# A change to a kernel

A Trainium2 kernel in raw Bass. Each change is traced through the code before it is run; then its result is given, and at the end why.

## The inputs

From the reference program:

~~~python
kernel_name = 'mk_hybrid_d1_jaxref_r4_6f4303'
~~~

The reference program's inputs, by name, type and shape:

~~~text
L0_attn_a_x: float32 [2, 2048, 256]
L0_attn_a_Wk: float32 [256, 256]
L0_attn_a_Wv: float32 [256, 256]
L0_attn_a_Wq: float32 [256, 256]
L0_attn_a_Wout: float32 [256, 256]
L0_attn_a_W0: float32 [256, 256]
L0_attn_a_W1: float32 [256, 256]
L0_attn_a_Wg_decay: float32 [1, 256]
L0_attn_a_bg_decay: float32 [1]
L0_attn_a_Wg_lr: float32 [1, 256]
L0_attn_a_bg_lr: float32 [1]
L0_attn_a_Wg_mom: float32 [1, 256]
L0_attn_a_bg_mom: float32 [1]
L0_attn_b_W_dq: float32 [256, 64]
L0_attn_b_W_uq: float32 [64, 256]
L0_attn_b_W_dkv: float32 [256, 64]
L0_attn_b_W_uk: float32 [64, 256]
L0_attn_b_W_uv: float32 [64, 256]
L0_attn_b_W_o: float32 [256, 256]
L0_ffn_gamma: float32 [256]
L0_ffn_beta: float32 [256]
L0_ffn_w_q: float32 [2048, 256]
L0_ffn_keys: float32 [8, 64, 2, 128]
L0_ffn_key_in: float32 [4096, 256]
L0_ffn_key_out: float32 [4096, 256]
~~~

## The kernel

This version passes the check below. Parts that the changes do not touch are left out, as marked.

~~~python
from contextlib import ExitStack
import concourse.bass as bass
from concourse import mybir
F32, F16, BF16 = mybir.dt.float32, mybir.dt.float16, mybir.dt.bfloat16
U16 = mybir.dt.uint16
ALU, ACT, AX = mybir.AluOpType, mybir.ActivationFunctionType, mybir.AxisListType
P = 128
D = 256
DH = D // P
BATCH, SEQ = 2, 2048
T = BATCH * SEQ
BLK = 512
BT = BLK // P
NBLK = T // BLK
# ... lines 15 to 17 left out
ONE = 1
class Chain:
    def __init__(self, eng, sem, base=0):
        self.eng, self.sem, self.base, self.n = eng, sem, base, 0
# ... lines 22 to 35 left out
NY, AHEAD = 3, 3
XT_IN_AT = 13
NH, NK, KD, TOPK = 8, 64, 128, 8
# ... lines 39 to 50 left out
class FeatureNorm:
    LEAD = 5
    def __init__(self, nc, sem, ctx, tag, xt_dram, ident):
        def sb(name, shape, dt=F32):
            return ctx.enter_context(nc.sbuf_tensor(tag + "ln_" + name, shape, dt))
        self.nc, self.xt_dram, self.ident = nc, xt_dram, ident
        self.y = [sb(f"y{i}", [P, BT, D]) for i in range(NY)]
        self.xln, self.xt = ([sb(f"{n}{u}", [P, BT, D]) for u in range(2)] for n in ("xln", "xt"))
        self.xt = [x[:].rearrange("p t d -> p (t d)").rearrange("p (h b) -> p h b", h=DH) for x in self.xt]
        self.stats, self.mv = ([sb(f"{n}{u}", [P, BT, w]) for u in range(2)] for n, w in (("stats", 6), ("mv", 2)))
        self.var_eps, self.rstd = ([sb(f"{n}{u}", [P, BT]) for u in range(2)] for n in ("var_eps", "rstd"))
        self.tmp, self.gate = sb("tmp", [P, BT]), sb("gate", [P, 1])
        self.bn_st = sb("bn_st", [P, DH, NBLK, 6])
        self.pxt = [ctx.enter_context(nc.psum_tensor(f"{tag}ln_pxt{u}", [P, DH, BLK], F32)) for u in range(2)]
        self.y_ready, self.steps = sem(tag + "ln_y_ready"), sem(tag + "ln_steps")
        self.y_stored = [sem(f"{tag}ln_y_stored{i}") for i in range(NY)]
        self.xt_stored = [sem(f"{tag}ln_xt_stored{u}") for u in range(2)]
        self.var_ready, self.root_ready = sem(tag + "ln_var_ready"), sem(tag + "ln_root_ready")
        self.xln_ready, self.xt_ready = sem(tag + "ln_xln_ready"), sem(tag + "ln_xt_ready")
        self.xt_copied, self.counted = sem(tag + "ln_xt_copied"), sem(tag + "ln_counted")
# ... lines 71 to 151 left out
class AttentionAhead:
    WEIGHTS_AT = 2
    def __init__(self, sem, tag, rows, first_w, second_w, W_dq, W_dkv, W_uq, W_uk, W_uv):
        self.rows = rows
        self.up = {"q": first_w[:, 0, :], "k": first_w[:, 1, :], "v": second_w[:, 0, :]}
        self.down = second_w[:, 1, :].rearrange("p (h c) -> p h c", h=DH)
        self.parameters = W_dq, W_dkv, W_uq, W_uk, W_uv
        self.x_loaded, self.var_ready, self.root_ready, self.up_zero, self.weights_loaded = (sem(tag + "en_" + n) for n in (
            "x_loaded", "var_ready", "root_ready", "up_zero", "weights_loaded"))
# ... lines 161 to 168 left out
def product_key_memory(nc, sem, tag, stage, x_dram, y_dram, xt_dram, ident, weights, gamma, beta, ahead=None):
    with ExitStack() as ctx:
        def sb(name, shape, dt=F32):
            return ctx.enter_context(nc.sbuf_tensor(tag + name, shape, dt))
# ... lines 173 to 178 left out
        with ExitStack() as first:
            def fb(name, shape, dt=F32):
                return first.enter_context(nc.sbuf_tensor(tag + name, shape, dt))
# ... lines 182 to 212 left out
        routed_experts(nc, sem, tag, x_dram, y_dram, xt_dram, ident, xt_in, wct, kin_t, kout, scale, shift,
                       xt_loaded, hidden, ahead)
def routed_experts(nc, sem, tag, x_dram, y_dram, xt_dram, ident, xt_in, wct, kin_t, kout, scale, shift, xt_loaded,
                   hidden, ahead):
    with ExitStack() as ctx:
        def sb(name, shape, dt=F32):
            return ctx.enter_context(nc.sbuf_tensor(tag + name, shape, dt))
        def pb(name, shape):
            return ctx.enter_context(nc.psum_tensor(tag + name, shape, F32))
# ... lines 222 to 276 left out
        PAIRS = ((0, 0), (0, 1), (1, 0))
        assert NG == 2 * NS
        def above(eng, s, value):
            if not isinstance(value, int) or value > 0:
                eng.wait_ge(s, ONE + value)
# ... lines 282 to 289 left out
        block = ctx.enter_context(nc.Block())
        @block.gpsimd
        def _(pool):
            nc.gpsimd.iota(rank_iota[:], pattern=[[1, TOPK], [0, TOPK]], base=0, channel_multiplier=0,
                           allow_small_or_imprecise_dtypes=True).then_inc(iota_ready, 1)
            nc.gpsimd.iota(y_iota[:], pattern=[[1, P], [0, PAIR]], base=0, channel_multiplier=0,
                           allow_small_or_imprecise_dtypes=True).then_inc(iota_ready, 1)
            def split_xt(c, slot):
                pool.wait_ge(xt_copied, ONE + c + 1)
                nc.gpsimd.tensor_tensor(xt[slot][:, 1, :, :], xt_in[:], xt[slot][:, 0, :, :], ALU.subtract).then_inc(xt_lo_ready, 1)
            def split_weighted(c, slot, s):
                pool.wait_ge(hi_ready, ONE + c * NS + s + 1)
                if s + 2 < NS or s + 1 < NS and exists(c + 1):
                    pool.wait_ge(hot_ready, ONE + c * NS + s + 3)
                hi, lo = step_parts(slot, s)
                nc.gpsimd.tensor_tensor(lo, weighted[s % WR], hi, ALU.subtract).then_inc(lo_ready, 1)
            def one(c, slot):
                for s in range(NS):
                    split_weighted(c, slot, s)
                    if s == XT_AT and exists(c + 2):
                        split_xt(c + 2, slot)
            split_xt(0, 0)
            split_xt(1, 1)
            if ahead is not None:
                for n in "qkv":
                    nc.gpsimd.memset(ahead.up[n], 0.0).then_inc(ahead.up_zero, 1)
            rounds(pool, one)
# ... lines 317 to 319 left out
        def _(sp):
# ... lines 321 to 341 left out
            for m in range(len(tail_rows)):
                sp.dma_start(en_x[m], y_view[:, m * BT:(m + 1) * BT, :]).then_inc(ahead.x_loaded, 16)
# ... lines 344 to 346 left out
            if ahead is not None:
                sp.wait_ge(ahead.weights_loaded, ONE + 16 * 5)
        @block.tensor
        def _(pe):
# ... lines 351 to 435 left out
        def _(act):
# ... lines 437 to 505 left out
            for m in range(len(tail_rows)):
                act.wait_ge(ahead.var_ready, ONE + m + 1)
                nc.scalar.activation(en_rstd[m], en_var[m], ACT.Sqrt).then_inc(ahead.root_ready, 1)
        @block.vector
        def _(dve):
            PICK_STEPS = 13
            def first_maxima(c, u, sides=(0, 1)):
# ... lines 513 to 515 left out
                for side in sides:
                    for h in range(NH):
                        k0 = (side * NH + h) * NK
# ... lines 519 to 537 left out
            def first_keys(u):
                for side in range(2):
                    for h in range(NH):
                        k0 = (side * NH + h) * NK
# ... lines 542 to 667 left out
            for m in range(len(tail_rows)):
                dve.wait_ge(ahead.x_loaded, ONE + 16 * len(tail_rows))
# ... lines 670 to 676 left out
                nc.vector.tensor_scalar_add(en_var[m], en_mv[m][:, :, 1], LN_EPS).then_inc(ahead.var_ready, 1)
            for m in range(len(tail_rows)):
                dve.wait_ge(ahead.root_ready, ONE + m + 1)
# ... lines 680 to 687 left out
def memory_gradients(nc, sem, read, x_dram, xt_dram, ident, parameters, w, grad0t, feature_stats, experts, gate_w,
# ... lines 689 to 691 left out
    with ExitStack() as ctx:
        def sb(name, shape, dt=F32):
            return ctx.enter_context(nc.sbuf_tensor("mg_" + name, shape, dt))
        def ring(name, shape, n, dt=F32):
            return [sb(f"{name}{i}", shape, dt) for i in range(n)]
        def pb(name):
            return ctx.enter_context(nc.psum_tensor("mg_" + name, [P, DH * P * 2], F32))
# ... lines 699 to 713 left out
        XG, SLOTS = 4, 4
# ... lines 715 to 720 left out
        kin_loaded, kout_loaded = ([sem(f"mg_{n}{i}") for i in range(SLOTS)] for n in ("kin_loaded", "kout_loaded"))
# ... lines 722 to 739 left out
        block = ctx.enter_context(nc.Block())
        def above(eng, what, value):
            if value > 0:
                eng.wait_ge(what, ONE + value)
# ... lines 744 to 759 left out
        def _(sp):
# ... lines 761 to 767 left out
            def load_kin(j):
                above(sp, prep_taken, FIRST_KIN + DH * (j - SLOTS + 1) if j >= SLOTS else 0)
                sp.dma_start(kin[j % SLOTS][:], key_in.rearrange("(x y) d -> y x d", y=P)[:, j * XG:(j + 1) * XG, :]).then_inc(
                    kin_loaded[j % SLOTS], 16)
            def load_kout(j):
                above(sp, kout_lo, j - SLOTS + 1)
                sp.dma_start(kout[j % SLOTS][:], key_out.rearrange("(x y) d -> y x d", y=P)[:, j * XG:(j + 1) * XG, :]).then_inc(
# ... lines 775 to 817 left out
        def _(pool):
            nc.gpsimd.memset(ident[:], 0.0).then_inc(ident_zero, 1)
            pool.wait_ge(ident_zero, ONE + 1)
            nc.gpsimd.affine_select(out=ident[:], in_=ident[:], compare_op=ALU.not_equal, fill=1.0, base=0,
                                    pattern=[[-1, P]], channel_multiplier=1).then_inc(ident_ready, 1)
        @block.tensor
        def _(pe):
# ... lines 825 to 839 left out
            def prepare(n):
# ... lines 841 to 851 left out
                else:
                    i = kin_item(n)
                    j, dh = i // DH, i % DH
                    pe.wait_ge(kin_loaded[j % SLOTS], ONE + (j // SLOTS + 1) * 16)
# ... lines 856 to 945 left out
        def _(act):
# ... lines 947 to 955 left out
            def root(c):
                act.wait_ge(s["var_ready"], ONE + c + 1)
                nc.scalar.activation(rstd[c % 2][:], var_eps[c % 2][:], ACT.Sqrt).then_inc(s["root_ready"], 1)
# ... lines 959 to 967 left out
            def copy_parameters():
                for i, (_, name, bank, sign) in enumerate(turned):
                    act.wait_ge(w_turned, ONE + i + 1)
                    nc.scalar.mul(w[name][:].rearrange("p h d -> p (h d)"), bank[:], sign).then_inc(w_copied, 1)
                act.wait_ge(w_product, ONE + 1)
                nc.scalar.copy(w["W0WkT"][:].rearrange("p h d -> p (h d)"), p_errt[:]).then_inc(w_copied, 1)
            def round_kout(j):
                act.wait_ge(kout_loaded[j % SLOTS], ONE + (j // SLOTS + 1) * 16)
                nc.scalar.mul(kout_home(j, 0), kout[j % SLOTS][:], E_SCALE).then_inc(kout_hi, 1)
# ... lines 977 to 1008 left out
        def _(dve):
# ... lines 1010 to 1107 left out
class ReadInput:
    def __init__(self, nc, sem, row_slots, x_dram, xt_dram):
        self.row_slots = [row_slots[:, 2 * i:2 * i + 2, :] for i in range(AHEAD + 2)]
        self.xt = [r.rearrange("p a d -> p (a d)").rearrange("p (h t) -> p h t", h=DH) for r in self.row_slots[0:AHEAD]]
        self.x = self.row_slots[AHEAD:]
        self.xt_loaded, self.x_loaded = ([sem(f"mr_{n}{i}") for i in range(k)] for n, k in (("xt_loaded", AHEAD), ("x_loaded", 2)))
        self.rows, self.xt_dram = x_dram.rearrange("(n p) d -> p n d", p=P), xt_dram
    def load_xt(self, eng, c):
        eng.dma_start(self.xt[c % AHEAD], self.xt_dram[c, :, :, :]).then_inc(self.xt_loaded[c % AHEAD], 16)
    def load_x(self, eng, c):
        eng.dma_start(self.x[c % 2], self.rows[:, c * 2:c * 2 + 2, :]).then_inc(self.x_loaded[c % 2], 16)
def memory_read(nc, sem, norm, read, y_dram, first_w, second_w):
    with ExitStack() as ctx:
        def pair(name, shape):
            return [ctx.enter_context(nc.sbuf_tensor(f"mr_{name}{u}", shape, F32)) for u in range(2)]
# ... lines 1123 to 1129 left out
        block = ctx.enter_context(nc.Block())
        def above(eng, what, value):
            if value > 0:
                eng.wait_ge(what, ONE + value)
        @block.sync
        def _(sp):
            def load_xt(c):
                above(sp, pre_ready, c - AHEAD + 1)
                read.load_xt(sp, c)
            for c in range(NCH + norm.LEAD - 1):
                if c + AHEAD < NCH:
                    load_xt(c + AHEAD)
                if c < NCH:
                    norm.store_rows(sp, c, out_rows)
                norm.sync_step(sp, c)
            norm.wait_stored(sp)
        @block.tensor
        def _(pe):
            def pre(c):
                u = c % 2
                pe.wait_ge(xt_loaded[c % AHEAD], ONE + (c // AHEAD + 1) * 16)
# ... lines 1151 to 1173 left out
        def _(act):
            def load_x(c):
                above(act, norm.y_ready, c - 1)
                read.load_x(act, c)
            def sigmoid(c):
                act.wait_ge(pre_ready, ONE + c + 1)
                above(act, hid_ready, c - 1)
                nc.scalar.activation(sig[c % 2][:], p_pre[c % 2][:], ACT.Sigmoid).then_inc(sig_ready, 1)
            sigmoid(0)
            for c in range(NCH + norm.LEAD - 1):
                if c + 1 < NCH:
                    sigmoid(c + 1)
                norm.scalar_step(act, c)
                if c + 2 < NCH:
                    load_x(c + 2)
            norm.feature_root(act)
        @block.vector
        def _(dve):
            def hidden(c):
                dve.wait_ge(sig_ready, ONE + c + 1)
                above(dve, out_ready, c - 1)
                nc.vector.tensor_tensor(hid[c % 2][:], p_pre[c % 2][:], sig[c % 2][:], ALU.mult).then_inc(hid_ready, 1)
            def residual(c):
                dve.wait_ge(out_ready, ONE + c + 1)
                dve.wait_ge(x_loaded[c % 2], ONE + (c // 2 + 1) * 16)
                norm.wait_rows_free(dve, c)
                nc.vector.tensor_tensor(norm.rows_of(c), p_out[c % 2][:], x[c % 2], ALU.add).then_inc(norm.y_ready, 1)
            chain = Chain(dve, norm.steps)
            hidden(0)
            for c in range(NCH + norm.LEAD - 1):
                if c + 1 < NCH:
                    hidden(c + 1)
                if c < NCH:
                    residual(c)
                norm.vector_step(dve, chain, c)
            norm.feature_scales(dve)
def neural_memory(nc, sem, read, x_dram, xt_dram, ident, Wk, Wv, Wq, Wout, W0, W1, gate_w, gate_b, experts, first_w, second_w):
    with ExitStack() as ctx:
        def sb(name, shape=(P, DH, D)):
            return ctx.enter_context(nc.sbuf_tensor("nm_" + name, list(shape), F32))
# ... lines 1214 to 1216 left out
        memory_gradients(nc, sem, read, x_dram, xt_dram, ident, {"W0": W0, "Wk": Wk, "Wv": Wv, "W1": W1, "Wout": Wout}, w,
                         grad0t, feature_stats, experts, gate_w, gate_b, Wq, first_w, second_w)
AH, DK, DC = 16, 16, 64
HG = 4
NU = BATCH * AH // HG
GD = HG * DK
QT, QB, STEP = SEQ // P, SEQ // BLK, BLK // P
PAIRS = ((0, 0), (0, 1), (1, 0), (0, 2), (2, 0), (1, 1))
KS_ROWS = len(PAIRS) * DK
M_ROWS = 3
VC = DK + 1
NEG = -1e30
UNIT = sum(STEP * qb + STEP for qb in range(QB))
LOAD_AT, LOAD_EVERY = 2, 2
RING = 3
# ... lines 1232 to 1266 stand in the diff
        def pair(name, shape, dt=F32):
            return [sb(f"{name}{u}", shape, dt) for u in range(2)]
        def pb(name, shape):
            return ctx.enter_context(nc.psum_tensor("ap_" + name, shape, F32))
        XIN, EARLY = 3, len(ahead.rows)
        xln, down, up = ahead.rows, ahead.down, ahead.up
# ... lines 1273 to 1276 left out
        parts = {n: pair("parts_" + n, [P, 3, DH, BLK], BF16) for n in "qk"}
        rest = {n: pair("rest_" + n, [P, DH, CH]) for n in "qk"}
        v = pair("v", [P, AH // HG, BT, HG, VC])
        p_xt, p_v = pb("p_xt", [P, DH, CH]), pb("p_v", [P, DH, CH])
        p_c = [pb(f"p_c{u}", [P, 512]) for u in range(2)]
        p_up = {n: [pb(f"p_{n}{u}", [P, DH, CH]) for u in range(2)] for n in "qk"}
        v_ones = sem("ap_v_ones")
# ... lines 1284 to 1287 left out
        x_loaded, stored = [sem(f"ap_x_loaded{i}") for i in range(XIN)], [sem(f"ap_stored{u}") for u in range(2)]
        per = NBLK // BATCH
        STORES = 16 * 5
        scale = {"q": 0.25, "k": 1.0}
        rows = x_dram.rearrange("(n p) d -> p n d", p=P)
        block = ctx.enter_context(nc.Block())
        def part_of(name, n, part):
            return parts[name][n // 2 % 2][:, part, :, n % 2 * CH:(n % 2 + 1) * CH]
        def above(eng, what, value):
            if value > 0:
                eng.wait_ge(what, ONE + value)
        @block.sync
        def _(sp):
# ... lines 1301 to 1303 left out
            for m in range(EARLY, EARLY + XIN):
                load(m)
            for n in range(NCH):
                m = n // 2
                b, j, u = m // per, m % per, m % 2
                if n % 2 == 0 and n // 2 + XIN + EARLY < NBLK:
                    load(n // 2 + XIN + EARLY)
# ... lines 1311 to 1314 left out
                dst = v_dram[b * groups:(b + 1) * groups, :, j * BT * HG * VC:(j + 1) * BT * HG * VC].rearrange("g p c -> p g c")
                sp.dma_start(dst, v[u][:].rearrange("p g t h c -> p g (t h c)")).then_inc(stored[u], 16)
                for k, name in enumerate("qk"):
                    sp.wait_ge(s["third_" + name], ONE + n + 1)
# ... lines 1319 to 1338 stand in the diff
                above(pe, s["xln_ready"], n // 2 + 1 - EARLY)
                above(pe, s["xt_copied"], n)
                for t in range(2):
                    for h in range(DH):
                        last = nc.tensor.transpose(p_xt[:, h, t * P:(t + 1) * P],
                                                   xln[n // 2 % 2][:, n % 2 * 2 + t, h * P:(h + 1) * P], ident[:])
# ... lines 1345 to 1370 left out
        @block.scalar
        def _(act):
            def root(m):
                act.wait_ge(s["var_ready"], ONE + m + 1 - EARLY)
                nc.scalar.activation(rstd[m % 2][:], var_eps[m % 2][:], ACT.Sqrt).then_inc(s["root_ready"], 1)
            def copy_xt(n):
                act.wait_ge(s["xt_ready"], ONE + n + 1)
                above(act, s["c_ready"], n - 1)
                nc.scalar.copy(xt[n % 2][:], p_xt[:]).then_inc(s["xt_copied"], 1)
            def copy_compressed(n):
# ... lines 1381 to 1390 stand in the diff
                if n + 2 < NCH:
                    copy_xt(n + 2)
                if u == 0:
                    above(act, stored[n // 2 % 2], n // 4 * STORES)
                for name in "qk":
# ... lines 1396 to 1400 left out
                for t in range(2):
                    last = nc.scalar.copy(v[n // 2 % 2][:, :, u * 2 + t, :, 0:DK], p_v[:, t, :].rearrange("p (g h c) -> p g h c", h=HG, c=DK))
                last.then_inc(s["v_copied"], 1)
                for name in "qk":
# ... lines 1405 to 1409 left out
        def _(dve):
            chain = Chain(dve, s["ln_steps"])
            def statistics(m):
                dve.wait_ge(x_loaded[m % XIN], ONE + ((m - EARLY) // XIN + 1) * 16)
# ... lines 1414 to 1422 left out
            def normalise(m):
                dve.wait_ge(s["root_ready"], ONE + m + 1 - EARLY)
# ... lines 1425 to 1427 left out
                    last = nc.vector.tensor_scalar(xln[m % 2][:, t, :], xin[m % XIN][:, t, :], mv[m % 2][:, t, 0:1],
                                                   rstd[m % 2][:, t:t + 1], ALU.subtract, ALU.mult)
                last.then_inc(s["xln_ready"], 1)
# ... lines 1431 to 1437 stand in the diff
                    dve.wait_ge(s["first_" + name], ONE + n + 1)
                    above(dve, s["third_" + name], n - 1)
                    nc.vector.scalar_tensor_tensor(rest[name][u][:], p_up[name][u][:], scale[name], part_of(name, n, 0),
                                                   ALU.mult, ALU.subtract).then_inc(s["rest_" + name], 1)
                if ahead < NBLK:
                    if u == 0:
                        normalise(ahead)
                    else:
                        statistics(ahead)
                for name in "qk":
# ... lines 1448 to 1450 left out
def attention_plan():
    steps = [(n, qb, kt) for n in range(NU) for qb in range(QB) for kt in range(STEP * qb + STEP)]
    weight = [2 * 2 * (BLK - P * max(0, kt - STEP * qb)) + 400 for n, qb, kt in steps]
# ... lines 1454 to 1465 left out
    for k, (_, n, h, qt, kb) in enumerate(pieces):
        last_of[n * QB + qt // STEP] = k
    AHEAD = 2
# ... lines 1469 to 1472 left out
    for g in range(len(steps)):
# ... lines 1474 to 1479 left out
        while k < len(pieces) and done + cost(pieces[k]) / unit_cost / 2 < target:
            fresh.append(pieces[k])
            done += cost(pieces[k]) / unit_cost
            if k in last_of.values():
                closed.append(pieces[k][1] * QB + pieces[k][3] // STEP)
# ... lines 1485 to 1487 left out
    for b, e in enumerate(ends[:-1]):
        turns[e + 2].append(("o", b))
    for g, here in enumerate(turns):
# ... lines 1491 to 1497 stand in the diff
        def sb(name, shape, dt=F32):
# ... lines 1499 to 1525 stand in the diff
        def above(eng, what, value):
            if value > 0:
                eng.wait_ge(what, ONE + value)
        def unit_loaded(eng, n):
# ... lines 1530 to 1542 stand in the diff
                    r, which = i // 2, i % 2
                    tile, part = ((q, k)[which], PAIRS[r][which])
                    src = qk_dram[which, part, n * GD:(n + 1) * GD, :].rearrange("(h d) t -> d h t", d=DK)
                    sp.dma_start(tile[slot][r * DK:(r + 1) * DK, :, :], src).then_inc(loaded[slot], 16)
                else:
                    sp.dma_start(v[slot][:].rearrange("p t h c -> p (t h c)"), v_dram[n, :, :]).then_inc(loaded[slot], 16)
            def rows(b):
                n, qb = b // QB, b % QB
                sp.wait_ge(s["m_ready"], ONE + b + 1)
                for a in range(M_ROWS):
                    for h in range(HG):
                        dst = q[n % SLOTS][KS_ROWS + a:KS_ROWS + a + 1, h, qb * BLK:(qb + 1) * BLK].rearrange("o (x p) -> o x p", p=P)
                        sp.dma_start(dst, m_rows[h * STEP:(h + 1) * STEP, a, :]).then_inc(s["m_loaded"], 16)
            def store(b):
                n, qb = b // QB, b % QB
                sp.wait_ge(s["ao_ready"], ONE + b + 1)
# ... lines 1559 to 1571 stand in the diff
                    due = g % UNIT >= LOAD_AT and (g % UNIT - LOAD_AT) % LOAD_EVERY == 0 and i < N_LOADS
                    if m == 1:
                        due, i = g < N_LOADS, g
                    if due and m < NU:
# ... lines 1576 to 1583 left out
            for i in range(2):
                sp.wait_ge(stored[i], ONE + 16 * len(ends) // 2)
        @block.tensor
        def _(pe):
            number = 0
            def row_scores(n, h, qt, kb):
                nonlocal number
                slot, bank = n % SLOTS, p_ring[number % RING]
# ... lines 1592 to 1598 left out
                last.then_inc(s["turn_ready"], 1)
                number += 1
            def turn_maxima(b):
                nonlocal number
                above(pe, s["turn_taken"], number - (RING - 1))
                pe.wait_ge(s["row_max_ready"], ONE + b + 1)
                nc.tensor.transpose(p_ring[number % RING][:, 0:P], row_max[:], ident[:]).then_inc(s["turn_ready"], 1)
                number += 1
            def turn_output(b):
                nonlocal number
                bank = p_ring[number % RING]
# ... lines 1610 to 1613 left out
                last.then_inc(s["turn_ready"], 1)
                number += 1
            def take_turns(of_step):
                for turn in of_step:
# ... lines 1618 to 1621 left out
                    elif turn[0] == "max":
# ... lines 1623 to 1625 left out
                        if n == 0 and qt % STEP == 0 and (h, kb) == (0, 0):
                            pe.wait_ge(first_loaded[qt // STEP], ONE + 16 * 2 * len(PAIRS))
# ... lines 1628 to 1653 left out
            pe.wait_ge(s["made"], ONE + 3)
            take_turns(prologue)
            pe.wait_ge(s["ones_set"], ONE + SLOTS)
            pe.wait_ge(s["p_o_zero"], ONE + 1)
            for g in range(NST):
                if steps[g][2] == 0:
                    pe.wait_ge(s["m_loaded"], ONE + (starts.index(g) + 1) * 16 * M_ROWS * HG)
# ... lines 1661 to 1665 left out
                if g:
                    weigh_values(g - 1)
                take_turns(turns[g][b:])
            weigh_values(NST - 1)
# ... lines 1670 to 1681 stand in the diff
                for pair in range(2):
                    act.wait_ge(s["s_ready"], ONE + 2 * g + pair + 1)
                    above(act, s["pv_done"], g - 1)
                    nc.scalar.activation(prob[g % 2][:, 2 * pair:2 * pair + 2, off:BLK], p_s[pair][:, :, off:BLK],
                                         ACT.Exp).then_inc(s["prob_ready"], 1)
                if g - 1 in ends:
                    copy_out(ends.index(g - 1))
            copy_out(len(ends) - 1)
        @block.vector
        def _(dve):
            number = 0
            def take_max(piece):
                nonlocal number
                kind, n, h, qt, kb = piece
                qb, row = qt // STEP, h * STEP + qt % STEP
# ... lines 1697 to 1699 left out
                dve.wait_ge(s["turn_ready"], ONE + number + 1)
                nc.vector.reduce_max(part_max[qb][:, row, kb:kb + 1], one[:, 0:cols], axis=AX.X).then_inc(s["turn_taken"], 1)
                number += 1
            def maxima(b):
                qb = b % QB
                dve.wait_ge(s["turn_taken"], ONE + number)
                if b:
                    dve.wait_ge(s["m_ready"], ONE + b)
                nc.vector.reduce_max(row_max[:, 0:ROWS], part_max[qb][:, :, 0:qb + 1], axis=AX.X).then_inc(s["row_max_ready"], 1)
            def split_maxima(b):
                nonlocal number
                bank = p_ring[number % RING][0:ROWS, 0:P]
                dve.wait_ge(s["turn_ready"], ONE + number + 1)
                above(dve, s["m_loaded"], b * 16 * M_ROWS * HG)
                nc.vector.tensor_scalar_mul(m_rows[:, 0, :], bank, -1.0).then_inc(s["m_steps"], 1)
                dve.wait_ge(s["m_steps"], ONE + 2 * b + 1)
                nc.vector.scalar_tensor_tensor(m_rest[:], bank, -1.0, m_rows[:, 0, :], ALU.mult, ALU.subtract).then_inc(s["turn_taken"], 1)
                dve.wait_ge(s["turn_taken"], ONE + number + 1)
                nc.vector.tensor_copy(m_rows[:, 1, :], m_rest[:]).then_inc(s["m_steps"], 1)
                dve.wait_ge(s["m_steps"], ONE + 2 * b + 2)
                nc.vector.tensor_tensor(m_rows[:, 2, :], m_rest[:], m_rows[:, 1, :], ALU.subtract).then_inc(s["m_ready"], 1)
                number += 1
            def normalise(b):
                nonlocal number
                dve.wait_ge(s["turn_ready"], ONE + number + 1)
                bank = p_ring[number % RING][:].rearrange("p (t h c) -> p t h c", t=STEP, h=HG)
# ... lines 1726 to 1732 stand in the diff
                number += 1
            def take_turns(of_step):
                for turn in of_step:
                    if turn[0] == "o":
                        normalise(turn[1])
                    elif turn[0] == "m":
                        split_maxima(turn[1])
                    elif turn[0] == "r":
# ... lines 1741 to 1746 stand in the diff
                nc.vector.memset(part_max[qb][:], NEG).then_inc(s["floor_set"], 1)
            dve.wait_ge(s["row_zero"], ONE + 1)
            dve.wait_ge(s["floor_set"], ONE + QB)
            take_turns(prologue)
# ... lines 1751 to 1753 left out
def attention_output(nc, sem, norm, x_dram, y_dram, ao_dram, W_o):
    with ExitStack() as ctx:
        def pair(name, shape):
            return [ctx.enter_context(nc.sbuf_tensor(f"ao_{name}{u}", shape, F32)) for u in range(2)]
        wo = ctx.enter_context(nc.sbuf_tensor("ao_wo", [P, DH, D], F32))
        rows = [ctx.enter_context(nc.sbuf_tensor(f"ao_rows{i}", [P, 2, D], F32)) for i in range(AHEAD)]
        rows_t, x = pair("rows_t", [P, DH, CH]), pair("x", [P, 2, D])
        p_t = [ctx.enter_context(nc.psum_tensor(f"ao_p_t{u}", [P, DH, CH], F32)) for u in range(2)]
        p_y = [ctx.enter_context(nc.psum_tensor(f"ao_p_y{u}", [P, 2, D], F32)) for u in range(2)]
        wo_loaded, turned, copied, summed = (sem("ao_" + n) for n in ("wo_loaded", "turned", "copied", "summed"))
        rows_loaded, x_loaded = ([sem(f"ao_{n}{u}") for u in range(k)] for n, k in (("rows_loaded", AHEAD), ("x_loaded", 2)))
        ain, xin, yout = (d.rearrange("(n p) d -> p n d", p=P) for d in (ao_dram, x_dram, y_dram))
        block = ctx.enter_context(nc.Block())
        def above(eng, what, value):
            if value > 0:
                eng.wait_ge(what, ONE + value)
        @block.sync
        def _(sp):
            def load_rows(c):
                above(sp, turned, c - AHEAD + 1)
                sp.dma_start(rows[c % AHEAD][:], ain[:, c * 2:c * 2 + 2, :]).then_inc(rows_loaded[c % AHEAD], 16)
            for c in range(AHEAD):
                load_rows(c)
            sp.dma_start(wo[:], W_o.rearrange("(h p) d -> p h d", p=P)).then_inc(wo_loaded, 16)
            for c in range(NCH + norm.LEAD - 1):
                if c + AHEAD < NCH:
                    load_rows(c + AHEAD)
                if c < NCH:
                    norm.store_rows(sp, c, yout)
                norm.sync_step(sp, c)
            norm.wait_stored(sp)
        @block.tensor
        def _(pe):
            def turn(c):
                u = c % 2
                pe.wait_ge(rows_loaded[c % AHEAD], ONE + (c // AHEAD + 1) * 16)
# ... lines 1790 to 1812 left out
        def _(act):
            def load_x(c):
                above(act, norm.y_ready, c - 1)
                act.dma_start(x[c % 2][:], xin[:, c * 2:c * 2 + 2, :]).then_inc(x_loaded[c % 2], 16)
            def copy_rows(c):
                act.wait_ge(turned, ONE + c + 1)
                above(act, summed, c - 1)
                nc.scalar.copy(rows_t[c % 2][:], p_t[c % 2][:]).then_inc(copied, 1)
            load_x(0)
            load_x(1)
            copy_rows(0)
            for c in range(NCH + norm.LEAD - 1):
                if c + 1 < NCH:
                    copy_rows(c + 1)
                norm.scalar_step(act, c)
                if c + 2 < NCH:
                    load_x(c + 2)
            norm.feature_root(act)
        @block.vector
        def _(dve):
            chain = Chain(dve, norm.steps)
            for c in range(NCH + norm.LEAD - 1):
                if c < NCH:
                    dve.wait_ge(summed, ONE + c + 1)
                    dve.wait_ge(x_loaded[c % 2], ONE + (c // 2 + 1) * 16)
                    norm.wait_rows_free(dve, c)
                    nc.vector.tensor_tensor(norm.rows_of(c), p_y[c % 2][:], x[c % 2][:], ALU.add).then_inc(norm.y_ready, 1)
                norm.vector_step(dve, chain, c)
            norm.feature_scales(dve)
LATER_OF_EXPERTS = """
# ... lines 1843 to 1845 left out
""".split()
LATER_OF_TAIL = "en_x_loaded en_var_ready en_root_ready en_up_zero en_weights_loaded".split()
LATER_OF_NORM = """
xt2_loaded gb_loaded bn_steps bn_var_ready bn_root_ready ln_y_ready ln_steps ln_y_stored0 ln_y_stored1
ln_y_stored2 ln_xt_stored0 ln_xt_stored1 ln_var_ready ln_root_ready ln_xln_ready ln_xt_ready ln_xt_copied
ln_counted
""".split()
LATER_OF_READ = """
mr_pre_ready mr_sig_ready mr_hid_ready mr_out_ready mr_xt_loaded0 mr_xt_loaded1 mr_xt_loaded2 mr_x_loaded0
mr_x_loaded1
""".split()
LATER_OF_ATTENTION = """
at_made at_mask_zero at_turn_ready at_turn_taken at_row_max_ready at_m_steps at_m_ready
at_m_loaded at_s_ready at_prob_ready at_pv_done at_out_copied at_ao_steps at_ao_ready at_ones_set
at_floor_set at_p_o_zero at_row_zero at_loaded0 at_loaded1 at_loaded2 at_v_loaded at_first_loaded0
at_first_loaded1 at_first_loaded2 at_first_loaded3 at_stored0 at_stored1
""".split()
class StageSemaphores:
    def __init__(self, nc, later=()):
        self.nc, self.sems, self.later = nc, [], {}
        for name in later:
            self.later[name] = self.nc.alloc_semaphore(name=name)
            self.sems.append(self.later[name])
            self.nc.gpsimd.sem_inc(self.later[name], ONE)
    def __enter__(self):
        return self.sem
    def sem(self, name):
        if name in self.later:
            return self.later[name]
        self.sems.append(self.nc.alloc_semaphore(name=name))
        self.nc.sync.sem_inc(self.sems[-1], ONE)
        return self.sems[-1]
    def __exit__(self, kind, value, trace):
        if kind is None:
            self.nc.all_engine_barrier()
            self.nc.clear_and_free_semaphores(self.sems)
            self.nc.all_engine_barrier()
def hybrid_block(nc, a, out):
    def scratch(name, shape, dt=F32):
        return nc.dram_tensor(name, shape, dt, kind="Internal").ap()
    x = a["L0_attn_a_x"].rearrange("b s d -> (b s) d")
    y = out.rearrange("b s d -> (b s) d")
    x1, x2, x3 = (scratch(n, (T, D)) for n in ("x1", "x2", "x3"))
    xt0, xt = (scratch(n, (NCH, P, DH, CH)) for n in ("xt0", "xt"))
    qk = scratch("qk", (2, 3, BATCH * D, SEQ), BF16)
    v = scratch("v", (NU, P, QT * HG * VC))
    ao = scratch("attn_rows", (T, D))
# ... lines 1893 to 1897 left out
        return a["L0_ffn_" + name]
    with ExitStack() as ctx:
        first_w, second_w = (ctx.enter_context(nc.sbuf_tensor(n, [P, DH, D], F32)) for n in ("first_w", "second_w"))
# ... lines 1901 to 1907 stand in the diff
            read = ReadInput(nc, f1_sem, row_slots, x, xt0)
            ahead = AttentionAhead(f1_sem, "f1_", normed_rows, first_w, second_w, b("W_dq"), b("W_dkv"), b("W_uq"), b("W_uk"), b("W_uv"))
            with StageSemaphores(nc) as sem:
                neural_memory(nc, sem, read, x, xt0, ident, m("Wk"), m("Wv"), m("Wq"), m("Wout"), m("W0"), m("W1"),
                              [m("Wg_decay"), m("Wg_lr"), m("Wg_mom")], [m("bg_decay"), m("bg_lr"), m("bg_mom")],
                              (f("w_q"), f("keys"), f("key_in"), f("key_out"), *weights), first_w, second_w)
# ... lines 1914 to 1923 stand in the diff
def kernel(**inputs):
    import numpy as _np
    import concourse.bacc as _bacc
    from concourse import mybir as _mybir
# ... lines 1928 to 1930 left out
    for name, value in inputs.items():
        a = _np.ascontiguousarray(value)
        arrays[f"in_{name}"] = a
        aps[name] = nc.dram_tensor(f"in_{name}", a.shape, _mybir.dt.from_np(a.dtype), kind="ExternalInput").ap()
    out = nc.dram_tensor("out", (BATCH, SEQ, D), F32, kind="ExternalOutput").ap()
# ... lines 1936 to 1938 left out
~~~

## The check

Each version is built for the chip and then run in the instruction-level simulator with its race detector on. The run must end, and the outputs must be finite and agree with the reference within bounds. A version can fail by a data race, a semaphore race, a deadlock, NaN or inf, wrong values, a read of memory that it has not written, or a refusal by the build. The simulator fills memory that was never written with NaN and refuses most reads of bytes that still belong to an earlier tile.

## Change 1, to the kernel above

~~~diff
--- before.py
+++ after.py
@@ -1232,35 +1232,7 @@
 LEAD, CATCH_UP = 0.58, 1.6
 def piece_columns(qt, kb):
     return min(BLK, (qt + 1) * P - kb * BLK)
-class UnitStart:
-    BLOCKS = 2
-    def __init__(self, nc, sem, ctx, qk_dram):
-        def sb(name, shape, dt=BF16):
-            return ctx.enter_context(nc.sbuf_tensor("at_" + name, shape, dt))
-        self.nc, self.qk_dram = nc, qk_dram
-        self.q0, self.k0 = sb("q0", [P, HG, SEQ]), sb("k0", [P, HG, SEQ])
-        self.identb, self.mask_rows, self.mask_cols = (sb(n, [P, P]) for n in ("identb", "mask_rows", "mask_cols"))
-        self.first_loaded = [sem(f"at_first_loaded{i}") for i in range(QB)]
-        self.mask_zero, self.made = sem("at_mask_zero"), sem("at_made")
-    def load_queries(self, eng, c):
-        for r, (part, _) in enumerate(PAIRS):
-            src = self.qk_dram[0, part, 0:GD, c * BLK:(c + 1) * BLK].rearrange("(h d) t -> d h t", d=DK)
-            eng.dma_start(self.q0[r * DK:(r + 1) * DK, :, c * BLK:(c + 1) * BLK], src).then_inc(self.first_loaded[c], 16)
-    def load_keys(self, eng, c):
-        for i in range(len(PAIRS)):
-            r = (i + len(PAIRS) // 2) % len(PAIRS)
-            src = self.qk_dram[1, PAIRS[r][1], 0:GD, c * BLK:(c + 1) * BLK].rearrange("(h d) t -> d h t", d=DK)
-            eng.dma_start(self.k0[r * DK:(r + 1) * DK, :, c * BLK:(c + 1) * BLK], src).then_inc(self.first_loaded[c], 16)
-    def make_masks(self, pool):
-        nc = self.nc
-        nc.gpsimd.memset(self.mask_rows[:], 0.0).then_inc(self.mask_zero, 1)
-        nc.gpsimd.memset(self.mask_cols[:], 0.0).then_inc(self.mask_zero, 1)
-        pool.wait_ge(self.mask_zero, ONE + 2)
-        nc.gpsimd.affine_select(out=self.mask_rows[:], in_=self.mask_rows[:], compare_op=ALU.is_ge, fill=NEG, base=0,
-                                pattern=[[-1, P]], channel_multiplier=1).then_inc(self.made, 1)
-        nc.gpsimd.affine_select(out=self.mask_cols[:], in_=self.mask_cols[:], compare_op=ALU.is_ge, fill=NEG, base=0,
-                                pattern=[[1, P]], channel_multiplier=-1).then_inc(self.made, 1)
-def attention_project(nc, sem, ahead, unit, x_dram, qk_dram, v_dram, ident):
+def attention_project(nc, sem, ahead, x_dram, qk_dram, v_dram, ident):
     with ExitStack() as ctx:
         def sb(name, shape, dt=F32):
             return ctx.enter_context(nc.sbuf_tensor("ap_" + name, shape, dt))
@@ -1319,20 +1291,8 @@
                     for h in range(DH):
                         dst = qk_dram[k, :, b * D + h * P:b * D + (h + 1) * P, j * BLK:(j + 1) * BLK].rearrange("a r t -> r a t")
                         sp.dma_start(dst, parts[name][u][:, :, h, :]).then_inc(stored[u], 16)
-                if m == per:
-                    for i in range(2):
-                        sp.wait_ge(stored[i], ONE + STORES * per // 2)
-                    unit.load_queries(sp, 0)
-                if m == per + 1:
-                    unit.load_keys(sp, 0)
-                if m == per + 2:
-                    unit.load_queries(sp, 1)
-            unit.load_keys(sp, 1)
             for u in range(2):
                 sp.wait_ge(stored[u], ONE + STORES * NBLK // 2)
-        @block.gpsimd
-        def _(pool):
-            unit.make_masks(pool)
         @block.tensor
         def _(pe):
             def transpose(n):
@@ -1381,10 +1341,10 @@
                 act.wait_ge(s["c_ready"], ONE + n + 1)
                 above(act, s["v_ready"], n - 1)
                 nc.scalar.copy(ct[n % 2][:], p_c[n % 2][:, 0:CH]).then_inc(s["c_copied"], 1)
-            root(EARLY)
             copy_xt(0)
             copy_xt(1)
             copy_compressed(0)
+            root(EARLY)
             act.wait_ge(v_ones, ONE + 2)
             for n in range(NCH):
                 u = n % 2
@@ -1431,7 +1391,6 @@
             for u in range(2):
                 nc.vector.memset(v[u][:, :, :, :, DK:DK + 1].rearrange("p g t h c -> p (g t h) c"), 1.0).then_inc(v_ones, 1)
             statistics(EARLY)
-            nc.vector.tensor_copy(unit.identb[:], ident[:]).then_inc(unit.made, 1)
             for n in range(NCH):
                 u, ahead = n % 2, n // 2 + 2 + n % 2
                 for name in "qk":
@@ -1491,7 +1450,7 @@
         for turn in here:
             assert turn[0] != "m" or g + 3 <= starts[turn[1]], (g, turn)
     return steps, turns, starts, ends, prologue
-def attention_units(nc, sem, unit, row_slots, out_t, qk_dram, v_dram, ao_dram, ident):
+def attention_units(nc, sem, out_t, qk_dram, v_dram, ao_dram, ident):
     steps, turns, starts, ends, prologue = attention_plan()
     NST, SLOTS, ROWS = len(steps), 3, HG * STEP
     with ExitStack() as ctx:
@@ -1499,27 +1458,27 @@
             return ctx.enter_context(nc.sbuf_tensor("at_" + name, shape, dt))
         def pb(name, shape):
             return ctx.enter_context(nc.psum_tensor("at_" + name, shape, F32))
-        identb, mask_rows, mask_cols = unit.identb, unit.mask_rows, unit.mask_cols
-        q = [unit.q0] + [sb(f"q{i}", [P, HG, SEQ], BF16) for i in range(1, SLOTS)]
-        k = [unit.k0] + [sb(f"k{i}", [P, HG, SEQ], BF16) for i in range(1, SLOTS)]
+        identb = sb("identb", [P, P], BF16)
+        mask_rows, mask_cols = sb("mask_rows", [P, P], BF16), sb("mask_cols", [P, P], BF16)
+        q = [sb(f"q{i}", [P, HG, SEQ], BF16) for i in range(SLOTS)]
+        k = [sb(f"k{i}", [P, HG, SEQ], BF16) for i in range(SLOTS)]
         v = [sb(f"v{i}", [P, QT, HG, VC]) for i in range(SLOTS)]
-        prob = [row_slots[:, 0:8, :].rearrange("p a d -> p (a d)").rearrange("p (h t) -> p h t", h=HG), sb("prob1", [P, HG, BLK])]
+        prob = [sb(f"prob{i}", [P, HG, BLK]) for i in range(2)]
         part_max, row_max = [sb(f"part_max{i}", [P, ROWS, QB]) for i in range(QB)], sb("row_max", [P, P])
         m_rows, m_rest = sb("m_rows", [ROWS, M_ROWS, P], BF16), sb("m_rest", [ROWS, P])
         recip = sb("recip", [P, STEP, HG])
-        ao = [row_slots[:, 8 + i, :].rearrange("p (t c) -> p t c", t=STEP) for i in range(2)]
+        ao = [sb(f"ao{i}", [P, STEP, GD]) for i in range(2)]
         gate = sb("gate", [P, 1])
         p_s = [pb(f"p_s{i}", [P, 2, BLK]) for i in range(2)]
         p_o = pb("p_o", [P, BLK])
         p_ring = [pb(f"p_ring{i}", [P, BLK]) for i in range(RING)]
-        names = ("turn_ready", "turn_taken", "row_max_ready", "m_steps", "m_ready",
+        names = ("made", "mask_zero", "turn_ready", "turn_taken", "row_max_ready", "m_steps", "m_ready",
                  "m_loaded", "s_ready", "prob_ready", "pv_done", "out_copied", "ao_steps", "ao_ready", "ones_set", "floor_set", "p_o_zero",
                  "row_zero")
         s = {n: sem("at_" + n) for n in names}
-        s["made"] = unit.made
         loaded = [sem(f"at_loaded{i}") for i in range(SLOTS)]
         v_loaded = sem("at_v_loaded")
-        first_loaded = unit.first_loaded
+        first_loaded = [sem(f"at_first_loaded{i}") for i in range(QB)]
         stored = [sem(f"at_stored{i}") for i in range(2)]
         N_LOADS = 2 * len(PAIRS) + 1
         block = ctx.enter_context(nc.Block())
@@ -1530,13 +1489,26 @@
             eng.wait_ge(loaded[n % SLOTS], ONE + (n // SLOTS + (n % SLOTS != 0)) * 16 * N_LOADS)
         @block.gpsimd
         def _(pool):
+            nc.gpsimd.memset(mask_rows[:], 0.0).then_inc(s["mask_zero"], 1)
+            nc.gpsimd.memset(mask_cols[:], 0.0).then_inc(s["mask_zero"], 1)
+            pool.wait_ge(s["mask_zero"], ONE + 2)
+            nc.gpsimd.affine_select(out=mask_rows[:], in_=mask_rows[:], compare_op=ALU.is_ge, fill=NEG, base=0,
+                                    pattern=[[-1, P]], channel_multiplier=1).then_inc(s["made"], 1)
+            nc.gpsimd.affine_select(out=mask_cols[:], in_=mask_cols[:], compare_op=ALU.is_ge, fill=NEG, base=0,
+                                    pattern=[[1, P]], channel_multiplier=-1).then_inc(s["made"], 1)
             for i in range(SLOTS):
+                if i == 0:
+                    pool.wait_ge(s["made"], ONE + 3)
                 for h in range(HG):
                     for c in range(QB):
                         last = nc.gpsimd.memset(k[i][KS_ROWS:KS_ROWS + M_ROWS, h, c * BLK:(c + 1) * BLK], 1.0)
                 last.then_inc(s["ones_set"], 1)
         @block.sync
         def _(sp):
+            def first_queries(c):
+                for r, (part, _) in enumerate(PAIRS):
+                    src = qk_dram[0, part, 0:GD, c * BLK:(c + 1) * BLK].rearrange("(h d) t -> d h t", d=DK)
+                    sp.dma_start(q[0][r * DK:(r + 1) * DK, :, c * BLK:(c + 1) * BLK], src).then_inc(first_loaded[c], 16)
             def load(n, i):
                 slot = n % SLOTS
                 if i < N_LOADS - 1:
@@ -1559,13 +1531,15 @@
                 g = n % (NU // BATCH)
                 first = n // (NU // BATCH) * SEQ + qb * BLK
                 sp.dma_start(ao_dram[first:first + BLK, g * GD:(g + 1) * GD].rearrange("(t p) c -> p t c", p=P),
-                             ao[b % 2]).then_inc(stored[b % 2], 16)
+                             ao[b % 2][:]).then_inc(stored[b % 2], 16)
+            first_queries(0)
+            first_queries(1)
             for turn in prologue:
                 if turn[0] == "m":
                     rows(turn[1])
             sp.dma_start(v[0][:].rearrange("p t h c -> p (t h c)"), v_dram[0, :, :]).then_inc(v_loaded, 16)
-            for c in range(unit.BLOCKS, QB):
-                unit.load_queries(sp, c)
+            first_queries(2)
+            first_queries(3)
             for g in range(NST):
                 n, i = g // UNIT, (g % UNIT - LOAD_AT) // LOAD_EVERY
                 for m, begin in ((n + 2, n * UNIT), (1, 0)):
@@ -1670,12 +1644,17 @@
             turn_output(len(ends) - 1)
         @block.scalar
         def _(act):
+            def first_keys_of(c):
+                for i in range(len(PAIRS)):
+                    r = (i + len(PAIRS) // 2) % len(PAIRS)
+                    src = qk_dram[1, PAIRS[r][1], 0:GD, c * BLK:(c + 1) * BLK].rearrange("(h d) t -> d h t", d=DK)
+                    act.dma_start(k[0][r * DK:(r + 1) * DK, :, c * BLK:(c + 1) * BLK], src).then_inc(first_loaded[c], 16)
             def copy_out(b):
                 act.wait_ge(s["pv_done"], ONE + ends[b] + 1)
                 above(act, s["ao_ready"], b)
                 nc.scalar.copy(out_t[:], p_o[:]).then_inc(s["out_copied"], 1)
-            for c in range(unit.BLOCKS, QB):
-                unit.load_keys(act, c)
+            for c in range(QB):
+                first_keys_of(c)
             for g in range(NST):
                 n, qb, kt = steps[g]
                 off = P * max(0, kt - STEP * qb)
@@ -1726,7 +1705,7 @@
                 nc.vector.reciprocal(recip[:], bank[:, :, :, DK]).then_inc(s["ao_steps"], 1)
                 above(dve, stored[b % 2], b // 2 * 16)
                 dve.wait_ge(s["ao_steps"], ONE + b + 1)
-                nc.vector.tensor_tensor(ao[b % 2].rearrange("p t (h c) -> p t h c", h=HG), bank[:, :, :, 0:DK],
+                nc.vector.tensor_tensor(ao[b % 2][:].rearrange("p t (h c) -> p t h c", h=HG), bank[:, :, :, 0:DK],
                                         recip[:].unsqueeze(3).to_broadcast([P, STEP, HG, DK]), ALU.mult).then_inc(s["turn_taken"], 1)
                 dve.wait_ge(s["turn_taken"], ONE + number + 1)
                 nc.vector.memset(gate[:], 0.0).then_inc(s["ao_ready"], 1)
@@ -1741,6 +1720,7 @@
                         maxima(turn[1])
                     else:
                         take_max(turn)
+            nc.vector.tensor_copy(identb[:], ident[:]).then_inc(s["made"], 1)
             nc.vector.memset(row_max[:], 0.0).then_inc(s["row_zero"], 1)
             nc.vector.memset(p_o[:], 0.0).then_inc(s["p_o_zero"], 1)
             for qb in range(QB):
@@ -1901,7 +1881,8 @@
         ident = ctx.enter_context(nc.sbuf_tensor("ident", [P, P], F32))
         weights = [ctx.enter_context(nc.sbuf_tensor(n, shape, dt)) for n, shape, dt in (
             ("wct_in", [P, DH, NSUB], F32), ("kin_in", [P, 2, DH, NE], F16), ("kout_in", [P, 2, NX, D], F16))]
-        row_slots = ctx.enter_context(nc.sbuf_tensor("row_slots", [P, 2 * (AHEAD + 2), D], F32))
+        shared = ctx.enter_context(ExitStack())
+        row_slots = shared.enter_context(nc.sbuf_tensor("row_slots", [P, 2 * (AHEAD + 2), D], F32))
         normed_rows = [row_slots[:, m * BT:(m + 1) * BT, :] for m in range(2)]
         later = LATER_OF_NORM + LATER_OF_EXPERTS + LATER_OF_TAIL
         with StageSemaphores(nc, ["f1_" + name for name in later] + LATER_OF_READ) as f1_sem:
@@ -1914,10 +1895,9 @@
             product_key_memory(nc, f1_sem, "f1_", lambda norm: memory_read(nc, f1_sem, norm, read, x1, first_w, second_w),
                                x1, x2, xt, ident, weights, f("gamma"), f("beta"), ahead)
         with StageSemaphores(nc, LATER_OF_ATTENTION) as sem:
-            with ExitStack() as unit_ctx:
-                unit = UnitStart(nc, sem, unit_ctx, qk)
-                attention_project(nc, sem, ahead, unit, x2, qk, v, ident)
-                attention_units(nc, sem, unit, row_slots, second_w[:].rearrange("p h d -> p (h d)"), qk, v, ao, ident)
+            attention_project(nc, sem, ahead, x2, qk, v, ident)
+            shared.close()
+            attention_units(nc, sem, second_w[:].rearrange("p h d -> p (h d)"), qk, v, ao, ident)
         with StageSemaphores(nc, ["f2_" + name for name in LATER_OF_EXPERTS]) as sem:
             product_key_memory(nc, sem, "f2_", lambda norm: attention_output(nc, sem, norm, x2, x3, ao, b("W_o")),
                                x3, y, xt, ident, weights, f("gamma"), f("beta"))
~~~

### Trace

1. Hunks in order.
- `UnitStart` goes; `attention_project` loses `unit`.
- Its sync section loses the early loads of `q0`/`k0` blocks 0 and 1 and a mid-loop `stored` wait. Its gpsimd section (masks, `mask_zero`, `made`) goes.
- On act, `root(EARLY)` moves behind `copy_xt(0)`, `copy_xt(1)`, `copy_compressed(0)`.
- On dve, the `identb` copy leaves this stage.
- `attention_units` allocates `identb`, masks, `q0`, `k0`, `prob0`, `ao0`, `ao1` itself, and takes `made`, `mask_zero`, `first_loaded` by name.
- Pool builds the masks there and waits `made` before the ones rows. sp loads all four query blocks, act all four key blocks, dve copies `identb`.
- `row_slots` moves to an `ExitStack` named `shared`, closed between the two stages.

2. Order of `root(EARLY)`. Could act now wait on something that itself needs `root_ready`? `EARLY = len(ahead.rows)` is 2, from `for m in range(2)`. `copy_xt(0)` needs `xt_ready` ONE+1. The PE transpose for n=0 asks `above(pe, s["xln_ready"], 0 + 1 - 2)`, which is negative, so nothing is waited for; n=1 gives the same, and n=2 and 3 give 0, also nothing. The first transpose that needs `xln_ready` is n=4 (value 1). Transpose 4 also needs `xt_copied` at 4, so `copy_xt(3)`, which sits in act's loop trip n=1, after `copy_compressed(0)` in both versions. The PE must therefore already issue compression 0 before transpose 4.
   - `copy_compressed(0)` needs `c_ready` 1 and `above(act, s["v_ready"], -1)`, which is empty.
   - dve at trip n=0 waits `first_q`, which act produces inside its loop, after the moved root, and only then runs `normalise(2)` with `root_ready` ONE+1.
   - `statistics(2)` waits `x_loaded[2]` at ONE+16, from `load(2)` on sp, with no act term in the printed lines.
   The chain is acyclic: act finishes its three copies, takes `var_ready` 1, runs the root, enters the loop.

3. Hazards on `var_eps[0]` and `rstd[0]`. A later root stays on the same act queue behind this one. `var_eps[0]` is rewritten by `statistics(4)`, which follows `normalise(2)` in dve order, and that waits `root_ready`. The delay does not widen any window.

4. Removed mid-stage loads. The removed waits guarded only the removed loads. The final `sp.wait_ge(stored[u], ONE + STORES * NBLK // 2)` stays: NBLK = 8, so ONE + 80*4 = ONE+320 per slot, which counts every store of `qk` and `v`. Each block m gives four stores per half... counted precisely, one v store per block and 2 names times DH=2 stores make 5, times 16 = 80, and four blocks use each slot. All writes to `qk` have landed before sp leaves the stage.

5. Who orders act's key loads after those stores? act now loads key blocks 0 and 1 at the top of the next `nc.Block()`, as it already loaded blocks 2 and 3 there with no semaphore from `stored`. The same boundary also covers reused SBUF, since before the change `k[1]` was memset by pool at the top with no wait. The boundary's code is not printed; nothing in this change alters it. What is new is that `attention_project` gives the block no gpsimd section. `memory_read` and `attention_output` are blocks without one too, and `routed_experts` then opens with unguarded `iota` writes on pool, into freshly allocated tensors. So the new accesses demand no ordering of another kind.

6. `shared.close()`. Does it free bytes still in use? `row_slots` backs `ahead.rows`, which is `xln` in `attention_project`. dve writes it in `normalise` and PE reads it in `transpose`. Both belong to the block that ended before the close; no DMA stores from it in that stage. `ReadInput` uses it only in the f1 stage, which `StageSemaphores.__exit__` closes with barriers. After the close, the printed lines of `attention_units` name no `row_slots`, and its argument is gone. `out_t` is `second_w`, which is allocated on `ctx` and lives. The tensor was the last one entered on `ctx`, after `weights`, and each stage's own stack is already popped, so it is freed in stack order. At the end `ctx` exits an empty `shared`.

7. Space, in bytes per partition.
   - Removed from the persistent set: `row_slots`, 2*5*256*4 = 10240.
   - Added to `attention_units`: `prob0` 4*512*4 = 8192, and `ao0`, `ao1` at 4*64*4 = 1024 each, so 2048. Sum 10240.
   - `q0`, `k0` (16384 each) and three 256-byte tiles were live during this stage before and are live now.
   The stage's total is identical. All moved sizes are multiples of 32, so padding is no term. `attention_project` becomes 33536 bytes smaller, and the later stages lose 10240. The limit is not approached further.

8. Names of semaphores. `sem("at_made")`, `sem("at_mask_zero")` and `at_first_loaded0..3` all stand in `LATER_OF_ATTENTION`, so the pre-raised ones are returned, each at ONE. No second allocation of a name occurs.

9. `made`. Increments: two `affine_select` on pool, one `tensor_copy` on dve. Waits: pool ONE+3 and `pe.wait_ge(s["made"], ONE + 3)`. Only the full total meets them, so no subset of increments can. dve's copy is its first instruction and waits on nothing, so pool's wait ends. `mask_zero` reaches ONE+2 before `affine_select` reads the zeroed tiles.

10. `identb`, masks: who writes before PE reads? dve and pool, and PE's wait stands before `take_turns(prologue)`. `ident` is an old, finished tensor. SBUF operands only, legal for pool.

11. `first_loaded[c]`. Queries: 6 DMAs on sp; keys: 6 on act; 12*16 = 192. PE waits `ONE + 16 * 2 * len(PAIRS)` = ONE+192. The count is the whole, so mixing two queues in one semaphore leaves no partial reading; the DMA page of the Trainium skill says only the full count means that data has landed.

12. Deadlock on sp: `first_queries(0)`, `(1)` come first, then `rows(b)`, which waits `m_ready`, then blocks 2 and 3. Could a prologue "m" need query block 2? The earlier text also loaded blocks 2 and 3 only after the prologue rows, and the plan is unchanged, with `AHEAD = 2`. A piece has kb no higher than its own block, and act issues all keys with no wait in front. Blocks 0 and 1 are thus complete without help from sp's later work.

13. Overlap in `k[0]`/`q[0]`: queries and keys fill partitions 0..95 (r*16 to 95). Pool's ones go to `KS_ROWS` = 96..98 of `k`, and `rows` to 96..98 of `q`. Disjoint. The added act DMAs are bf16 to bf16 without a cast, so HWDGE may issue them.

14. `prob` and `ao` are now tensor handles. `prob[g % 2][:, 2 * pair:...]` indexes either kind; `ao[b % 2][:]` is adapted at the store and the multiply. PE's use of `prob` lies in left-out lines, which already had to serve the handle `prob1`. `stored[b % 2]` still guards `ao` reuse.

15. Weighing. No fault was found. The change looks like a working, slower arrangement: loads and masks start later. The riskiest new access is the writing of `q`/`k`/mask bytes over the freed `row_slots` and project buffers. It is closed by the end of the project block together with sp's `stored` wait at ONE+320. The remaining doubt is the unprinted block boundary. A pass is the forecast.

Verdict before the run: it passes the check (chance of passing: 92 in 100).

### Result

The version failed with a semaphore race.

~~~text
SemaphoreRace: PE (I-20205) increments semaphore 134:ap_c_ready from 2 to 3 and is not ordered after Activation (I-20501)'s wait for it >= 2, which can be met by SP (I-20086) (incremented it to 1) and also by this update: on hardware the wait may pass after either.
~~~

## Trying a fix

PE's increment of `ap_c_ready` from 2 to 3 is compression 1. Activation's wait for >= 2 is `ONE + 0 + 1` in `copy_compressed(0)`; it counts SP's raise to 1 and compression 0. Were SP's raise late, compressions 0 and 1 alone would meet it. `ap_c_ready` is not in `LATER_OF_ATTENTION`, so `sem` raises it on SP just before this block. Formerly `root(EARLY)` came first: SP's raises, `load(EARLY)`, `x_loaded`, `statistics(EARLY)`, `var_ready`, root, `copy_xt`, PE. That chain put both compressions after every raise. Moving the root behind the copies cut it; transposes 0 and 1 need no `xln_ready`. Trace step 2 weighed only deadlock. A repair must order compression 1 after SP's raise; the root in front of `copy_xt(0)` does so for all early PE increments.

~~~diff
--- before.py
+++ after.py
@@ -1342,8 +1342,8 @@
                 above(act, s["v_ready"], n - 1)
                 nc.scalar.copy(ct[n % 2][:], p_c[n % 2][:, 0:CH]).then_inc(s["c_copied"], 1)
+            root(EARLY)
             copy_xt(0)
             copy_xt(1)
             copy_compressed(0)
-            root(EARLY)
             act.wait_ge(v_ones, ONE + 2)
             for n in range(NCH):
~~~

With the root first, Activation hands PE no `xt_copied` before `var_ready`, which follows SP's load and so all of SP's raises. Compressions 0 and 1 come after that. The order stood in the passing kernel, so no deadlock or space term is new. What remains is a fault in the next stage that this one hid: its `at_` semaphores are raised by pool before the project block, which now has no pool section. `attention_output` is a precedent for that. Chance of passing: 90 in 100.

The patched version passed the check.

The patch moves only `root(EARLY)`, so the pass bears out the cause. It also shows no hidden fault in the next stage, which the try had feared. It adds more than needed: all three copies wait behind the first load again. "must order compression 1 after SP's raise": after Activation's wait would serve too. "all early PE increments" is too wide: transpose 0 precedes any copy, so its increment of `xt_ready` is not ordered by the root. The numbering of compressions rests on left-out lines. The root between `copy_xt(0)` and `copy_xt(1)` would likely suffice, untested.

## Why change 1 failed

For a wait for at least a count, an uncounted increment is safe if ordered after the wait or after the increments counted; this rule decides. The load path through `x_loaded` and `var_ready` gave the second order.

By the code's arithmetic only the checker objects here: SP gives one, so a value of 2 always contains the PE's first increment, and a late SP increment only delays act. Not run on a chip.

The trace in hindsight. Step 2 took up the moved line and asked only about a cycle. It set down that transposes 0 and 1 wait for no `xln_ready` and that `copy_compressed(0)` "needs `c_ready` 1", yet never asked which increments could make up ONE+1.

Step 8 came closest: it found the `at_` names in `LATER_OF_ATTENTION`, "so the pre-raised ones are returned", without asking how the `ap_` names get their ONE. The printed `sem()` shows it: `self.nc.sync.sem_inc(self.sems[-1], ONE)`. Setting that beside the old `root(EARLY)` would have shown the lost path.

Step 3's "The delay does not widen any window" claims too much: it looked only at `var_eps` and `rstd`, while the delay left compression 1 unordered against SP's raise. Steps 5 and 15 placed the remaining doubt at the boundary behind the project block, which was the wrong place: the patched version leaves the key loads where step 5 found them, and passes. The counts in steps 4, 7 and 11 hold.

To carry over. When a wait is moved later or removed, list for each wait that it used to precede every set of increments that can meet it, a raise by another engine included. An increment that such a wait does not count but that could meet it in place of a counted one must be ordered after the wait, or after all the increments that it does count; check whether the moved wait was the path that gave this order.
